# A change to a kernel

A Trainium2 kernel in raw Bass. Each change is traced through the code before it is run; then its result is given, and at the end why.

## The inputs

From the reference program:

~~~python
kernel_name = 'mk_conv_seq_d2_conv_nhwc256_r2_77eefb'
~~~

The reference program's inputs, by name, type and shape:

~~~text
x: float32 [2, 128, 128, 128]
L0_conv_n1_g: float32 [128]
L0_conv_n1_b: float32 [128]
L0_conv_n2_g: float32 [128]
L0_conv_n2_b: float32 [128]
L0_conv_w1: float32 [2, 8, 16, 16]
L0_conv_b1: float32 [2, 8, 16]
L0_conv_w2: float32 [2, 8, 16, 16]
L0_conv_b2: float32 [2, 8, 16]
L0_conv_mw1: float32 [128, 512]
L0_conv_mb1: float32 [512]
L0_conv_mw2: float32 [512, 128]
L0_conv_mb2: float32 [128]
L1_conv_n1_g: float32 [128]
L1_conv_n1_b: float32 [128]
L1_conv_n2_g: float32 [128]
L1_conv_n2_b: float32 [128]
L1_conv_w1: float32 [2, 8, 16, 16]
L1_conv_b1: float32 [2, 8, 16]
L1_conv_w2: float32 [2, 8, 16, 16]
L1_conv_b2: float32 [2, 8, 16]
L1_conv_mw1: float32 [128, 512]
L1_conv_mb1: float32 [512]
L1_conv_mw2: float32 [512, 128]
L1_conv_mb2: float32 [128]
~~~

## The kernel

This version passes the check below. Parts that the changes do not touch are left out, as marked.

~~~python
from contextlib import ExitStack
import numpy as np
import concourse.bass as bass
from concourse import mybir
F32 = mybir.dt.float32
F32R = mybir.dt.float32r
I32 = mybir.dt.int32
ALU = mybir.AluOpType
ACT = mybir.ActivationFunctionType
P = 128
IMAGES, LAYERS = 2, 2
# ... lines 12 to 18 stand in the diff
ROWS = 4
TILES = H // ROWS
TOK = ROWS * W
GROUP = 4
CGROUPS = C // GROUP
BATCHES = KWS // GROUP
UNITS = 2 * BATCHES + 2
# ... lines 26 to 30 left out
STEPS = [(layer, image) for layer in range(LAYERS) for image in range(IMAGES)]
LAG = 2
PAIRS = TILES // 2
RS = PAIRS + 1
Z_POOL = TILES - 2
BATCH = (2, 4, 4, 5, 5, 5, 4, 3)
# ... lines 37 to 41 left out
EVEN = KWS + 1
# ... lines 43 to 45 left out
SOON = 24
V_DVE = SOON // 2 + 2
V_ACT = CGROUPS - V_DVE
# ... lines 49 to 55 stand in the diff
HELD_BANK = (6, 7, 0, 2)
def row_of():
    h = np.arange(P)
    h[:HALF], h[HALF] = np.arange(1, HALF + 1), 0
    return h
def dft_constants():
    n = np.arange(P, dtype=np.float64)
    h = row_of().astype(np.float64)
    turn = 2 * np.pi / P
# ... lines 65 to 70 left out
    fh = np.concatenate([np.cos(turn * np.outer(h, k)), np.sin(turn * np.outer(h, k[1:-1]))], 1) * scale
    k_of = np.concatenate([k, -k[1:-1]])
    ih = np.concatenate([np.cos(turn * np.outer(k_of, h[:HALF + 1])),
                         np.sin(turn * np.outer(k_of, -h[HALF + 1:]))], 1) * scale
    de = 2 * np.stack([cos, -sin], 2)[:, :KWS]
    do = 2 * np.stack([-sin, -cos], 2)[:, :KWS]
# ... lines 77 to 86 stand in the diff
        self.eng, self.sem, self.base, self.trip, self.n = eng, sem, 0, None, 0
    def add(self, ins):
        ins.then_inc(self.sem, 1)
        self.n += 1
    def settle(self):
        at = self.base + self.n
        self.eng.wait_ge(self.sem, at if self.trip is None else self.trip * self.per + at)
    def enter(self, trip, per, first):
        self.base, self.n, self.trip, self.per = self.base + self.n - first * per, 0, trip, per
    def leave(self, end):
        assert self.n == self.per, self.n
        self.base, self.n, self.trip = self.base + end * self.per, 0, None
def afno(nc, x, consts, params, out):
    ctx = ExitStack()
    with ctx:
        top = [(nc.sbuf_base + 63) // 64 * 64]
        def at(name, shape, offset, dtype=F32):
            return nc.alloc_sbuf_tensor_at(name, shape, dtype, offset=offset)
        def size(shape):
            return int(np.prod(shape[1:])) * 4
        def sb(name, shape, dtype=F32):
            offset = top[0]
            top[0] = (offset + size(shape) + 31) // 32 * 32
            return at(name, shape, offset, dtype)
        def sem(name):
            return ctx.enter_context(nc.semaphore(name))
        work_at = top[0]
        first = sb("first", [P, H, C])
        work_end = top[0]
        arena_at = [0, 0]
        arena = [None, None]
        for i in range(2):
            arena_at[i] = top[0]
# ... lines 120 to 126 stand in the diff
        def spec_of(s):
            return spectra[(s + 1) % 2]
        def y_of(s):
            return columns_of[s % 2]
        def v_of(s):
            return paired[(s + 1) % 2]
        def resid_of(s):
            return arena[s % 2]
# ... lines 135 to 145 stand in the diff
        gain1 = sb("gain1", [P, C])
        columns = sb("columns", [P, 2 + CHUNKS])
        gain2, beta2, mb1 = columns[:, 0:1], columns[:, 1:2], columns[:, 2:]
        mb1f = sb("mb1f", [P, LAYERS, CHUNKS])
        stats = sb("stats", [P, 2, 4 * ROWS, 3])
        rstd = sb("rstd", [P, 2, 4 * ROWS])
# ... lines 152 to 156 left out
        mw1raw = at("mw1raw", [P, LATENT], xout_at + size([P, ROWS, C]))
        o = work_at
        gsb = at("gsb", [P, 2, GROUP, P], o); o += size(gsb.shape)
        usb = at("usb", [P, 2, GROUP, P], o); o += size(usb.shape)
# ... lines 161 to 167 stand in the diff
        o = work_at
        xnext = at("xnext", [P, 4, ROWS, C], o); o += size(xnext.shape)
        gz = at("gz", [P, 4, ROWS, C], o); o += size(gz.shape)
        hn = at("hn", [P, 2, ROWS, C], o); o += size(hn.shape)
        gel = at("gel", [P, 2, CHUNKS, TOK], o); o += size(gel.shape)
# ... lines 173 to 186 left out
        pva = at("pva", [P, PB * ROWS], o); o += size(pva.shape)
        pn0 = at("pn0", [P, PB * ROWS], o); o += size(pn0.shape)
        ps = ctx.enter_context(nc.psum_tensor("ps", [P, 8, 512], F32))
        between = nc.dram_tensor("between", [IMAGES, H, W, C], F32).ap()
        aside = nc.dram_tensor("aside", [IMAGES, TILES, W, ROWS, C], F32).ap()
# ... lines 192 to 197 stand in the diff
        s1_mm, a_act, a_dve = (sem(n) for n in ("s1_mm", "a_act", "a_dve"))
        s2_mm, m1_mm, m2_mm = sem("s2_mm"), sem("m1_mm"), sem("m2_mm")
        g_out, e_out, u_out, o_out, v_out, y_done = (
            sem(n) for n in ("g_out", "e_out", "u_out", "o_out", "v_out", "y_done"))
        t_edge, x_mm = sem("t_edge"), sem("x_mm")
        ih_mm, v_act, v_dve = sem("ih_mm"), sem("v_act"), sem("v_dve")
        mlp_w, mlp_b_mm, mlp_b = sem("mlp_w"), sem("mlp_b_mm"), sem("mlp_b")
        iw_mm, h2_done, rs_done = sem("iw_mm"), sem("h2_done"), sem("rs_done")
        iw_soon = sem("iw_soon")
        hn_done, t_mm, hi_out, lo_out = sem("hn_done"), sem("t_mm"), sem("hi_out"), sem("lo_out")
        f1_mm, gelu_out, f2_mm, x_out, mb2_done, z_new = (
            sem("f1_mm"), sem("gelu_out"), sem("f2_mm"), sem("x_out"), sem("mb2_done"), sem("z_new"))
        xn_in = [sem(f"xn_in{i}") for i in range(4)]
        x_st = [sem(f"x_st{i}") for i in range(2)]
        last_in, row0_in, row0_st = sem("last_in"), sem("row0_in"), sem("row0_st")
        early_st, late_st = sem("early_st"), sem("late_st")
        gz_st = [sem(f"gz_st{i}") for i in range(4)]
        resid_in = [sem(f"resid_in{i}") for i in range(3)]
        dve_own, pool_own = sem("dve_own"), sem("pool_own")
# ... lines 217 to 223 left out
        def transfers(sp, dram, tile, j, r, done, row0, store):
            last = isinstance(j, int) and 4 * j + r == TILES - 1
# ... lines 226 to 229 left out
            for far, near, signal in whole:
                sp.dma_start(far if store else near, near if store else far).then_inc(signal, 16)
        block = ctx.enter_context(nc.Block())
        def inverse_std(dve, chain, m2, v, y, t):
# ... lines 234 to 247 left out
            chain.add(dve.tensor_tensor(t, t, v, ALU.mult))
            chain.settle()
            chain.add(dve.scalar_tensor_tensor(y, t, 1.5, y, ALU.add, ALU.mult))
            chain.settle()
        def spectrum_of(n):
# ... lines 253 to 260 stand in the diff
        def zrow(s, h):
            return rows_of(s)[:, :, bass.ds(h, 1), :].rearrange("p t h e -> p t (h e)")
        RESID_IN = (16 * 4, 16 * 4, 16 * (TILES - 8))
        def by_row(tile):
            return tile.rearrange("p h (t e) -> p h t e", e=2)
        def ztile(s, h0):
            return rows_of(s)[:, :, bass.ds(h0, ROWS), :].rearrange("p t h e -> p h t e")
        def gains(g):
            return pairs(g).unsqueeze(1).to_broadcast([P, ROWS, C // 2, 2])
# ... lines 270 to 286 stand in the diff
                sp.dma_start(mw1raw[:, :], params[layer]["mw1"]).then_inc(raw_in, 16)
                sp.dma_start(columns[:, :], params[layer]["columns"]).then_inc(raw_in, 16)
            def load_mlp(layer):
                p = params[layer]
                sp.dma_start(mw2[:, layer], p["mw2"].rearrange("(m k) c -> k m c", m=CHUNKS)).then_inc(mlp_in, 16)
                sp.dma_start(mb2rep[:, :], p["mb2"].to_broadcast([P, C])).then_inc(mlp_in, 16)
            def load_first(b, a, n, h):
                sp.dma_start(first[:, a:a + n, :], rows(source[0], h, n)).then_inc(x_in[b], 16)
            at_row = [ROWS * sum(BATCH[:b]) for b in range(len(BATCH) + 1)]
            for b in range(len(BATCH)):
                lo, hi = at_row[b], at_row[b + 1]
                if lo <= HALF < hi:
                    load_first(b, lo, HALF - lo, lo + 1)
                    sp.dma_start(first[:, HALF, :], source[0][0]).then_inc(row0_in, 16)
                    load_first(b, HALF + 1, hi - HALF - 1, HALF + 1)
# ... lines 302 to 307 stand in the diff
            turns = sorted(range(TILES), key=lambda t: t if t < R_DVE else 2 * (t - R_DVE) + 1)
            for t in turns:
                if t < R_DVE:
                    sp.wait_ge(r_dve, t + 1)
                else:
                    sp.wait_ge(r_done, t - R_DVE + 1)
                sp.dma_start(aside[0, slot_of(t)], first[:, ROWS * t:ROWS * t + ROWS, :]).then_inc(
                    early_st if t < EARLY else late_st, 16)
            def put_aside(s, j, r):
                sp.wait_ge(r_done, R_POOL0 + TILES * s + 4 * j + r + 1)
                to = aside[(s + 1) % 2, bass.ds(4 * j + r, 1)].rearrange("t w h c -> w (t h) c")
                sp.dma_start(to, gz[:, r]).then_inc(gz_st[r], 16)
            for s, (layer, _) in enumerate(STEPS):
                last = s == len(STEPS) - 1
                if s:
                    for i in range(2):
                        sp.wait_ge(x_st[i], 16 * (TILES // 2 * s - i))
                    sp.wait_ge(row0_st, 16 * (s - 1))
                    for r in range(4):
                        sp.wait_ge(gz_st[r], 16 * (TILES // 4) * s)
                else:
                    sp.wait_ge(early_st, 16 * EARLY)
                    sp.wait_ge(late_st, 16 * (TILES - EARLY))
                if s % IMAGES == 0:
                    load_raw(layer)
                sp.wait_ge(y_done, (UNITS + 1) * (s + 1))
                if s % IMAGES == 0:
# ... lines 335 to 341 stand in the diff
                def load_last():
                    for r in (2, 3):
                        transfers(sp, source[s + 1], xlast[:, r - 2], TILES // 4 - 1, r, last_in, row0_in, False)
                def store(j, r):
                    sp.wait_ge(x_out, X_CREDIT + TILES * s + 4 * j + r + 1)
# ... lines 347 to 350 left out
                for n in range(TILES):
                    sp.wait_ge(ih_mm, CGROUPS * s + n + 1)
                    sp.dma_start(resid_of(s)[:, ROWS * n:ROWS * n + ROWS, :], aside[s % 2, n]).then_inc(
                        resid_in[min(n // 4, 2)], 16)
                if s:
                    sp.wait_ge(x_out, X_CREDIT + TILES * s)
# ... lines 357 to 379 left out
            for i in range(2):
                sp.wait_ge(x_st[i], 16 * (TILES // 2) * len(STEPS))
            sp.wait_ge(row0_st, 16 * len(STEPS))
        @block.tensor
# ... lines 384 to 394 stand in the diff
                    pe.wait_ge(a_act, cg + 1)
                elif cg % 2:
                    pe.wait_ge(a_dve, CGROUPS // 2 * (s - 1) + cg // 2 + 1)
                else:
                    pe.wait_ge(a_act, CGROUPS + CGROUPS // 2 * (s - 1) + cg // 2 + 1)
            def dft_w(s):
# ... lines 401 to 410 left out
                for cg in range(CGROUPS):
# ... lines 412 to 415 left out
                    for i in range(GROUP):
                        mm = pe.matmul(ps[:, 2 + cg % 4, P * i:P * i + P], rows_of(s)[:, (GROUP * cg + i) // 2, :, i % 2], FW,
                                       start=True, stop=True)
                    mm.then_inc(s1_mm, 1)
            def dft_h(s, n):
                g, q = spectrum_of(n), n % 2
                b = g // 2
                if g >= 2:
# ... lines 424 to 468 stand in the diff
                pe.wait_ge(x_out, X_CREDIT + TILES * s - (s > 0))
                dft_h(s, 0)
                for cg in (CGROUPS - 2, CGROUPS - 1):
                    evicted(s, cg)
# ... lines 473 to 496 stand in the diff
                mm.then_inc(x_mm, 1)
            def turned(s, cg):
                if cg > SOON + 3:
                    pe.wait_ge(v_act, V_ACT * s + cg // 2 + 1 + (cg - SOON - 3) // 2)
                elif cg % 2:
# ... lines 502 to 504 left out
            def first_pair(s, a, b):
# ... lines 506 to 512 left out
                for bank, m, h0 in ((6, DE, 0), (7, DO, H - ROWS)):
                    dst = ps[:, bank - (2 if a else 0), 0:ROWS * GROUP * (b - a)]
                    mm = pe.matmul(dst, m, v_of(s)[:, t, h0:h0 + ROWS, :], start=True, stop=True)
                mm.then_inc(iw_soon if a == 0 else iw_mm, 1)
            def idft_h(s):
                pe.wait_ge(y_done, (UNITS + 1) * (s + 1) - 1)
                for cg in range(CGROUPS):
                    if cg == CGROUPS // 2:
                        pe.wait_ge(y_done, (UNITS + 1) * (s + 1))
                    if cg >= 4:
                        turned(s, cg - 4)
                    for i in range(GROUP):
                        ch, q = place(GROUP * cg + i)
                        mm = pe.matmul(ps[:, cg % 4, P * i:P * i + P],
# ... lines 527 to 530 left out
            def mlp_bias(s):
                pe.wait_ge(raw_in, RAW_IN * (s // IMAGES + 1))
                for m in range(CHUNKS):
                    mm = pe.matmul(ps[:, 3, m:m + 1], mw1raw[:, P * m:P * m + P], beta2[:, 0:1],
                                   start=(m == 0), stop=(m == CHUNKS - 1), skip_group_check=True)
                mm.then_inc(mlp_b_mm, 1)
            def idft_w(s, p):
                pe.wait_ge(h2_done, TILES * s + 2 * p)
                even = v_of(s)[:, :, bass.ds(p * ROWS, ROWS), :]
                odd = v_of(s)[:, :, bass.ds(p * -ROWS + (H - ROWS), ROWS), :]
                pe.matmul(ps[:, 6], DE, even, start=True, stop=True)
                if isinstance(p, int) and p == PAIRS - 1:
                    dst = ps[:, 7].rearrange("p (t h e) -> p t h e", h=ROWS, e=2)
                    pe.matmul(dst[:, :, 1:], DO, odd[:, :, 1:], start=True, stop=True, skip_group_check=True)
                    mm = pe.matmul(dst[:, :, 0], DE, odd[:, :, 0], start=False, stop=True, skip_group_check=True)
                else:
                    mm = pe.matmul(ps[:, 7], DO, odd, start=True, stop=True)
                mm.then_inc(iw_mm, 1)
            def turn(s, n, r):
# ... lines 550 to 552 left out
                for i in range(ROWS):
                    mm = pe.transpose(ps[:, 4 + r % 2, P * i:P * i + P], hn[:, r % 2, i, :], IDENT)
                mm.then_inc(t_mm, 1)
            def products(layer, r, m, bank):
                h, l = mw1h[:, layer, P * m:P * m + P], mw1l[:, layer, P * m:P * m + P]
                pe.matmul(bank, h, hth[:, r % 2, :], start=True, stop=False)
                pe.matmul(bank, h, htl[:, r % 2, :], start=False, stop=False)
                pe.matmul(bank, l, hth[:, r % 2, :], start=False, stop=True).then_inc(f1_mm, 1)
# ... lines 561 to 567 stand in the diff
                    pe.wait_ge(gelu_out, CHUNKS * (TILES * s - 1) + m + 1)
                    for i in range(ROWS):
                        mm = pe.matmul(ps[:, HELD % 2, P * i:P * i + P], gel[:, HELD % 2, m, P * i:P * i + P],
                                       mw2[:, (s - 1) // IMAGES, m, :], start=(m == 0 and i == 0), stop=(m == CHUNKS - 1),
                                       skip_group_check=True)
                mm.then_inc(f2_mm, 1)
# ... lines 574 to 579 left out
            def fc2(s, n, r, m):
# ... lines 581 to 583 left out
                for i in range(ROWS):
                    mm = pe.matmul(ps[:, r % 2, P * i:P * i + P], gel[:, r % 2, m, P * i:P * i + P], mw2[:, s // IMAGES, m, :],
                                   start=(m == 0 and i == 0), stop=(m == CHUNKS - 1), skip_group_check=True)
                if m == CHUNKS - 1:
                    mm.then_inc(f2_mm, 1)
            def keep_warm(n, bank=2):
                for _ in range(n):
                    pe.matmul(ps[:, bank, 0:P], IDENT, FH, start=True, stop=True)
# ... lines 592 to 633 left out
            for s in range(len(STEPS)):
                if s % IMAGES == 0:
                    dc_bias(s // IMAGES)
                dft_w(s)
                filter_(s)
                idft_h(s)
# ... lines 640 to 653 stand in the diff
                act.wait_ge(m1_mm, UNITS * s + n + 1)
                src = ps[:, 2 + q].rearrange("p (j k) -> p j k", j=GROUP)
                act.copy(usb[:, q, 0:kws, 0:EVEN], src[:, 0:kws, 0:EVEN]).then_inc(e_out, 1)
            def o_relu(s, n, q, kws=GROUP, first=False):
                act.wait_ge(u_out, UNITS * s + n + 1)
                if not first:
                    act.wait_ge(m2_mm, UNITS * s + n - 1)
                dst = osb[:, q, 0:kws, :].rearrange("p j k -> p (j k)")
                src = usb[:, q, 0:kws, :].rearrange("p j k -> p (j k)")
                act.activation(dst, src, ACT.Relu, bias=b1v[:, q:q + 1]).then_inc(o_out, 1)
            def v_out_(s, cg, r):
                act.wait_ge(ih_mm, CGROUPS * s + cg + 1)
                evict_v(act.copy, s, cg, r).then_inc(v_act, 1)
            def normal(s, j, r, part):
# ... lines 668 to 672 left out
                for i in (2 * part, 2 * part + 1):
                    row = resid_of(s)[:, bass.ds(ROWS * n + i, 1), :].rearrange("p h c -> p (h c)")
                    ins = act.activation(hn[:, r % 2, i, :], row, ACT.Identity,
                                         bias=shift[:, r // 2, r % 2 * ROWS + i:r % 2 * ROWS + i + 1],
# ... lines 677 to 679 left out
            def hi(s, n, r):
                act.wait_ge(t_mm, TILES * s + n + 1)
                act.copy(hth[:, r % 2, :], ps[:, 4 + r % 2]).then_inc(hi_out, 1)
            def gelu(s, n, r, m):
# ... lines 684 to 686 left out
                act.activation(gel[:, r % 2, m, :], ps[:, 2 + m % 2], ACT.Gelu, bias=mb1f[:, s // IMAGES, m:m + 1]).then_inc(
                    gelu_out, 1)
            def gelu_held(s, m):
                act.wait_ge(f1_mm, CHUNKS * (TILES * s - 1) + m + 1)
                if m == 0:
                    act.wait_ge(f2_mm, TILES * s - 2)
# ... lines 693 to 706 stand in the diff
                    for i in range(ROWS):
                        h = t * ROWS + i
                        ins = act.activation(zrow(0, h), pairs(first[:, h, :]), ACT.Identity,
                                             bias=pnm[:, h:h + 1], scale=prs[:, h:h + 1])
                    ins.then_inc(z_act, 1)
            for s in range(len(STEPS)):
                if s:
# ... lines 714 to 722 stand in the diff
                else:
                    act.wait_ge(early_st, 16 * EARLY)
                for q in range(2):
# ... lines 726 to 745 stand in the diff
                batch(BATCHES - 1, last=True)
                if s:
                    gelu_held(s, 0)
                    gelu_held(s, 1)
                act.wait_ge(y_done, (UNITS + 1) * (s + 1))
# ... lines 751 to 788 left out
                    tile(TILES // 4 - 1, r)
        @block.vector
        def _(dve):
            own = Chain(dve, dve_own)
            def scale_spectral(n):
                dve.wait_ge(dc_mm, n + 1)
                own.add(dve.tensor_scalar(dcbias[:, :], ps[:, 7, 0:2], DC, None, ALU.mult))
                own.add(dve.tensor_scalar(betarow[0:1, :], betarow[0:1, :], DC, None, ALU.mult))
# ... lines 797 to 803 stand in the diff
                for i in range(ROWS - 2, -1, -2):
                    src = buf[:, bass.ds(row + i, 2), :].rearrange("p h c -> p c h")
                    ins = dve.bn_stats(to[:, i:i + 2, :].rearrange("p h k -> p (h k)"), src)
                return ins
            dve.nop().then_inc(x_out, X_CREDIT)
            def chain_step(b, k):
                n = ROWS * BATCH[b]
                own_rows = slice(ROWS * sum(BATCH[:b]), ROWS * sum(BATCH[:b]) + n)
# ... lines 812 to 832 left out
            for b in range(len(BATCH)):
# ... lines 834 to 837 left out
                for i in range(2 * BATCH[b]):
                    h = ROWS * t0 + 2 * i
                    src = first[:, h:h + 2, :].rearrange("p h c -> p c h")
# ... lines 841 to 850 left out
            for b in range(len(BATCH)):
                t0 = sum(BATCH[:b])
                for t in range(t0 + PRO_POOL[b], t0 + BATCH[b] - PRO_ACT[b]):
                    for i in range(ROWS):
                        h = ROWS * t + i
                        ins = dve.tensor_scalar(zrow(0, h), pairs(first[:, h, :]), pst[:, h, 1:2], prs[:, h:h + 1],
# ... lines 857 to 865 stand in the diff
                    own.add(dve.tensor_copy(ps[:, 7, C:2 * C], gain1[:, :]))
                    dve.wait_ge(z_dve, Z_DVE0)
# ... lines 868 to 876 left out
                dve.tensor_tensor(first[:, h, :], first[:, h, :], tmp, ALU.add).then_inc(r_dve, 1)
            def combine(s, n, q, kws=GROUP):
                dve.wait_ge(e_out, UNITS * s + n + 1)
                odd = ps[:, 2 + q].rearrange("p (j k) -> p j k", j=GROUP)[:, 0:kws, EVEN:]
                u = usb[:, q, 0:kws, :]
                ops = (ALU.add, ALU.subtract) if kws > 1 else (ALU.subtract, ALU.add)
# ... lines 883 to 894 stand in the diff
                if kws == 1 or isinstance(b, int) and b == 0:
                    edge = yedge[:, 0 if kws > 1 else 1, :, :, q].rearrange("p r c -> p c r")
                    ins = dve.tensor_tensor(edge, v[:, :, 0], cl[:, :, 0], ALU.subtract)
                    if kws == 1:
                        ins.then_inc(y_done, 1)
                        return
                    own.add(ins)
                    dst, v, cl = y_of(s)[:, q, :, 2:2 * GROUP], v[:, :, 1:], cl[:, :, 1:]
                else:
                    dst = y_of(s)[:, q, :, bass.ds(2 * GROUP * b, 2 * GROUP)]
                v, cl = (t.rearrange("p c j r -> p c (j r)") for t in (v, cl))
                dve.tensor_tensor(dst, v, cl, ALU.subtract).then_inc(y_done, 1)
            def edges(s):
                dve.wait_ge(y_done, (UNITS + 1) * s + 4)
# ... lines 909 to 916 left out
            def edges_out(s):
                dve.wait_ge(x_mm, s + 1)
                dst = y_of(s)[:, :, :, 0:2].rearrange("p q c r -> p r q c")
                src = ps[:, 6, 0:2 * C].rearrange("p (r c q) -> p r q c", r=2, q=2)
                for r in range(2):
                    ins = dve.tensor_scalar(dst[:, r], src[:, r], 0.5, None, ALU.mult)
                ins.then_inc(y_done, 1)
# ... lines 924 to 936 left out
            def first_sums(s, a, b):
                t = slice(GROUP // 2 * a, GROUP // 2 * b)
                top, low = (by_row(resid_of(s)[:, ROWS * e:ROWS * e + ROWS, :])[:, :, t] for e in range(2))
                even, odd = (ps[:, bank - (2 if a else 0), 0:ROWS * GROUP * (b - a)].rearrange(
# ... lines 941 to 997 left out
            for s in range(len(STEPS)):
                last = s == len(STEPS) - 1
# ... lines 1000 to 1002 left out
                if s == 0:
                    for t in range(R_DVE):
                        residual(t)
# ... lines 1006 to 1038 stand in the diff
                        v_out_(s, 4 * j + r, r)
                if s % IMAGES == 0:
                    split_weights(s)
# ... lines 1042 to 1049 left out
                def pair(i, h):
# ... lines 1051 to 1076 left out
                    if nxt:
                        for e in range(2):
                            dve.wait_ge(xn_in[2 * h + e], 16 * ((TILES // 4 - h) * s + i))
                            rows_ = slice((2 + e) * ROWS, (3 + e) * ROWS)
# ... lines 1081 to 1269 left out
    params = [{n: given(f"L{layer}_{n}", a) for n, a in laid_out(layer).items()} for layer in range(LAYERS)]
# ... lines 1271 to 1274 left out
~~~

## The check

Each version is built for the chip and then run in the instruction-level simulator with its race detector on. The run must end, and the outputs must be finite and agree with the reference within bounds. A version can fail by a data race, a semaphore race, a deadlock, NaN or inf, wrong values, a read of memory that it has not written, or a refusal by the build. The simulator fills memory that was never written with NaN and refuses most reads of bytes that still belong to an earlier tile. The race detector takes semaphore waits and drains, with what follows from them, as order. Queue order serves between TensorE's matmuls and transposes, except in the row-tile case below; on another engine it does not order a compute instruction's write after an earlier compute instruction's read, whatever the distance. It also counts as data races, when nothing orders them, two engines on one PSUM bank and 32-partition quadrant, reads included; two matmuls from different row tiles of one tiling mode into one bank and quadrant; and two Pool instructions in which different Q7 cores both read or both write the same 16 partitions, the cores being counted from each operand's start partition. A wait on an engine's compute instruction covers its earlier compute instructions. Most reads of SBUF or PSUM bytes last written under another tensor's name are refused, padding included.

## Change 1, to the kernel above

~~~diff
--- before.py
+++ after.py
@@ -12,7 +12,8 @@
 H = W = C = 128
 HALF = C // 2
 BLOCK = 16
-BLOCKS = HALF // BLOCK
+QUART = HALF // 2
+BLOCKS = QUART // BLOCK
 LATENT = 4 * C
 CHUNKS = LATENT // P
 KWS = W // 2
@@ -49,7 +50,9 @@
 R_POOL0 = TILES - R_DVE
 ROW0_BATCH = 4
 Z_DVE0 = TILES - sum(PRO_ACT) - sum(PRO_POOL)
-SPEC_IN = 16 * 6
+SPEC_IN, VEC_IN = 16 * 13, 16 * 5
+PAIRED = UNITS // 2
+EDGE_PAIR = 4
 RAW_IN = MLP_IN = 16 * 2
 X_CREDIT = 2
 HELD = TILES - 1
@@ -77,10 +80,10 @@
     for d in (de, do):
         d[:, 0, 0], d[:, 0, 1] = cos[:, 0], cos[:, KWS]
     reverse = (k_of[:, None] % P == -k_of[None] % P).astype(np.float64)
-    block = (np.arange(P) % HALF) // BLOCK
+    block = (np.arange(P) % QUART) // BLOCK
     mask = (block[:, None] == np.arange(BLOCKS)[None]).astype(np.float64)
     parts = [fw.reshape(P, P), fh, ih, de.reshape(P, P).T, do.reshape(P, P).T, np.eye(P), reverse]
-    sign = np.where(np.arange(P) < HALF, 1.0, -1.0)[:, None]
+    sign = np.where(np.arange(P) % HALF < QUART, 1.0, -1.0)[:, None]
     return np.concatenate([*parts, mask, sign * mask, -sign * mask], 1).astype(np.float32)
 class Chain:
     def __init__(self, eng, sem):
@@ -120,7 +123,7 @@
             arena[i] = sb(f"arena{i}", [P, H, C])
         flat = [a[:, :, :].rearrange("p h c -> p (h c)") for a in arena]
         paired = [a.rearrange("p (t h e) -> p t h e", h=H, e=2) for a in flat]
-        spectra = [a.rearrange("p (k a b d) -> p k a b d", a=2, b=2, d=HALF) for a in flat]
+        spectra = [a.rearrange("p (k a g b d) -> p k a g b d", a=2, g=2, b=2, d=QUART) for a in flat]
         columns_of = [a.rearrange("p (q c k) -> p q c k", q=2, c=HALF) for a in flat]
         def rows_of(s):
             return paired[s % 2]
@@ -135,11 +138,13 @@
         cst = sb("cst", [P, CONSTS])
         FW, FH, IH, DE, DO, IDENT, REVERSE = (cst[:, i * P:(i + 1) * P] for i in range(7))
         mask = cst[:, 7 * P:].rearrange("p (s b) -> p s b", s=3)
-        w1s = sb("w1s", [P, 2, 2, 2, HALF])
-        w2s = sb("w2s", [P, 2, 2, HALF])
+        w1s = sb("w1s", [P, 2, 2, 2, QUART])
+        w2s = sb("w2s", [P, 2, 2, QUART])
+        swapped = sb("swapped", [P, 3, 2])
         wraw = sb("wraw", [P, 2, 2, 2, BLOCK])
         vectors = sb("vectors", [P, 4, 2])
-        gain64, beta64, b1v, dcbias = (vectors[:, i, :] for i in range(4))
+        b1v, dcbias = vectors[:, 2, :], vectors[:, 3, :]
+        gain64, beta64 = ((vectors[:, i, 0:1], swapped[:, i, 1:2]) for i in range(2))
         b2rep = sb("b2rep", [P, 2, 2, HALF])
         b2cols = sb("b2cols", [P, 2, HALF, 2])
         betarow = sb("betarow", [P, C])
@@ -161,7 +166,6 @@
         osb = at("osb", [P, 2, GROUP, P], o); o += size(osb.shape)
         vsb = at("vsb", [P, 2, HALF, GROUP, 2], o); o += size(vsb.shape)
         csb = at("csb", [P, 2, HALF, GROUP, 2], o); o += size(csb.shape)
-        nyq = at("nyq", [P, 2, P], o); o += size(nyq.shape)
         yedge = at("yedge", [P, 2, 2, HALF, 2], o); o += size(yedge.shape)
         tedge = at("tedge", [P, 2, 2, C], o); o += size(tedge.shape)
         assert o <= work_at + EARLY * size([P, ROWS, C])
@@ -192,6 +196,7 @@
         cst_in, mask_in = sem("cst_in"), sem("mask_in")
         x_in = [sem(f"x_in{b}") for b in range(len(BATCH))]
         spec_in, gain_in, raw_in, mlp_in = sem("spec_in"), sem("gain_in"), sem("raw_in"), sem("mlp_in")
+        vec_in = sem("vec_in")
         spec_built, dc_mm, spec_done = sem("spec_built"), sem("dc_mm"), sem("spec_done")
         st_pro, z_dve, z_act, z_pool, gz_done, r_done, r_dve = (
             sem(n) for n in ("st_pro", "z_dve", "z_act", "z_pool", "gz_done", "r_done", "r_dve"))
@@ -253,8 +258,8 @@
             return n if isinstance(n, int) and n < 2 else n - 2
         def place(c):
             return c % HALF, c // HALF
-        def evict_a(copy, s, q, cg, r):
-            dst = spec_of(s)[:, :, q, :, bass.ds(GROUP * cg, GROUP)]
+        def evict_a(copy, s, q, g, cg, r):
+            dst = spec_of(s)[:, :, q, g ^ q, :, bass.ds(GROUP * cg, GROUP)]
             return copy(dst, ps[:, 2 + r].rearrange("p (i k r) -> p k r i", i=GROUP, r=2))
         def pairs(row):
             return row.rearrange("p (t e) -> p t e", e=2)
@@ -270,17 +275,27 @@
         def evict_v(copy, s, cg, r):
             n = GROUP // 2
             return copy(v_of(s)[:, bass.ds(n * cg, n), :, :], ps[:, r].rearrange("p (t e h) -> p t h e", t=n, e=2))
+        def load_weights(eng, p):
+            for g in range(2):
+                for r in range(2):
+                    own_rows = slice(HALF * g + QUART * r, HALF * g + QUART * (r + 1))
+                    turn = slice(None, None, -1 if r else 1)
+                    for w, q0, q1, h in ((1, 0, 2, g), (0, 0, 1, g), (0, 1, 2, 1 - g)):
+                        given_rows = slice(QUART * h, QUART * (h + 1))
+                        eng.dma_start(wraw[own_rows, w, :, q0:q1], p["blocks"][given_rows, w, turn, q0:q1]).then_inc(
+                            spec_in, 16)
+            b2 = p["b2"].unsqueeze(0).to_broadcast([P, 2, 2, HALF])
+            eng.dma_start(b2rep[:, :, :, :], b2).then_inc(spec_in, 16)
         @block.sync
         def _(sp):
-            def load_spectral(layer):
+            def load_vectors(layer):
                 p = params[layer]
-                sp.dma_start(wraw[0:HALF], p["blocks"][0:HALF]).then_inc(spec_in, 16)
-                for j in range(2):
-                    sp.dma_start(wraw[HALF:, :, j], p["blocks"][HALF:, :, 1 - j]).then_inc(spec_in, 16)
-                sp.dma_start(vectors[:, 0:3, :], p["vectors"]).then_inc(spec_in, 16)
-                b2 = p["b2"].unsqueeze(0).to_broadcast([P, 2, 2, HALF])
-                sp.dma_start(b2rep[:, :, :, :], b2).then_inc(spec_in, 16)
-                sp.dma_start(betarow[0:1, :], p["n1_b"]).then_inc(spec_in, 16)
+                halves = p["vectors"].rearrange("(r g i) v q -> g r i v q", r=2, g=2)
+                for g in range(2):
+                    own_rows = slice(HALF * g, HALF * (g + 1))
+                    sp.dma_start(vectors[own_rows, 0:3, :], halves[g]).then_inc(vec_in, 16)
+                    sp.dma_start(swapped[own_rows, :, :], halves[1 - g]).then_inc(vec_in, 16)
+                sp.dma_start(betarow[0:1, :], p["n1_b"]).then_inc(vec_in, 16)
             def load_gain(layer):
                 sp.dma_start(gain1[:, :], params[layer]["n1_g"].to_broadcast([P, C])).then_inc(gain_in, 16)
             def load_raw(layer):
@@ -302,6 +317,7 @@
                 else:
                     load_first(b, lo, hi - lo, lo + (lo < HALF))
             sp.dma_start(cst[:, :CONSTS - MASKS], consts[:, :CONSTS - MASKS]).then_inc(cst_in, 16)
+            load_vectors(0)
             load_gain(0)
             def slot_of(t):
                 return 2 * t if t < TILES // 2 else 2 * (TILES - 1 - t) + 1
@@ -335,7 +351,8 @@
                     load_mlp(layer)
                 if not last and STEPS[s + 1][0] != layer:
                     load_gain(layer + 1)
-                    load_spectral(layer + 1)
+                    load_weights(sp, params[layer + 1])
+                    load_vectors(layer + 1)
                 def load(j, r):
                     sp.wait_ge(r_done, R_POOL0 + TILES * s + 4 * j + r - 3)
                     transfers(sp, source[s + 1], xnext[:, r], j, r, xn_in[r], row0_in, False)
@@ -384,11 +401,14 @@
         def _(pe):
             def dc_bias(n):
                 pe.wait_ge(spec_built, n + 1)
+                pe.wait_ge(vec_in, VEC_IN * (n + 1))
                 if n:
                     pe.wait_ge(h2_done, TILES * IMAGES * n)
                 for q in range(2):
-                    mm = pe.matmul(ps[:, 7, q:q + 1], w1s[0:HALF, 0, q].rearrange("p r c -> p (r c)"),
-                                   beta64[0:HALF, q:q + 1], start=(q == 0), stop=True, skip_group_check=True)
+                    for g in range(2):
+                        rows_, cols = slice(HALF * g, HALF * g + QUART), slice(HALF * (g ^ q), HALF * (g ^ q) + HALF)
+                        mm = pe.matmul(ps[cols, 7, q:q + 1], w1s[rows_, 0, q].rearrange("p r c -> p (r c)"),
+                                       beta64[q][rows_], start=(q == 0), stop=True, skip_group_check=True)
                 mm.then_inc(dc_mm, 1)
             def evicted(s, cg):
                 if s == 0:
@@ -424,45 +444,53 @@
                     pe.wait_ge(g_out, 2 * BATCHES * s + g - 1)
                 for i in range(GROUP):
                     mm = pe.matmul(ps[:, q, P * i:P * i + P],
-                                   spec_of(s)[:, GROUP * b + i, q].rearrange("p r c -> p (r c)"), FH,
+                                   spec_of(s)[:, GROUP * b + i, q].rearrange("p g r c -> p (g r c)"), FH,
                                    start=True, stop=True)
                 mm.then_inc(s2_mm, 1)
-            def mix1(s, n):
-                g, q = spectrum_of(n), n % 2
-                alone = n in (2, 3)
+            def mix1(s, p):
+                alone = p == 1
                 if not alone:
-                    pe.wait_ge(g_out, 2 * BATCHES * s + g + 1)
-                if n >= 2:
-                    pe.wait_ge(u_out, UNITS * s + n - 1)
-                def both(dst, src, w_even, w_odd, start):
-                    pe.matmul(dst[:, :, 0:EVEN], w_even, src[:, :, 0:EVEN], start=start, stop=True,
-                              skip_group_check=True)
-                    return pe.matmul(dst[:, :, EVEN:], w_odd, src[:, :, EVEN:], start=False, stop=True,
-                                     skip_group_check=True)
-                even, odd = (w1s[:, i, q].rearrange("p r c -> p (r c)") for i in range(2))
+                    pe.wait_ge(g_out, 2 * BATCHES * s + spectrum_of(2 * p + 1) + 1)
+                if p:
+                    pe.wait_ge(u_out, UNITS * s + 2 * p)
+                def quarters(j0, j1, depth, k0, k1, kind, start):
+                    for q in range(2):
+                        for g in range(2):
+                            own_rows = slice(HALF * g + depth[0], HALF * g + depth[1])
+                            cols = slice(HALF * (g ^ q), HALF * (g ^ q) + HALF)
+                            dst = ps[cols, 2 + q].rearrange("p (j k) -> p j k", j=GROUP)[:, 0:j1 - j0] if alone else \
+                                ps[cols, 2 + q].rearrange("p (j k) -> p j k", j=GROUP)[:, j0:j1]
+                            mm = pe.matmul(dst[:, :, k0:k1], w1s[own_rows, kind, q].rearrange("p r c -> p (r c)"),
+                                           gsb[own_rows, q, j0:j1, k0:k1], start=start, stop=True, skip_group_check=True)
+                    return mm
                 if alone:
-                    dst = ps[:, 2 + q, 0:P].rearrange("p (j k) -> p j k", j=1)
-                    mm = both(dst, nyq[HALF:P, q].rearrange("p (j k) -> p j k", j=1), odd[HALF:P], even[HALF:P], True)
-                else:
-                    dst = ps[:, 2 + q].rearrange("p (j k) -> p j k", j=GROUP)
-                    src = gsb[:, q]
-                    if g >= 2:
-                        mm = both(dst, src, even, odd, True)
-                    else:
-                        both(dst[:, 1:], src[:, 1:], even, odd, True)
-                        both(dst[:, 0:1], src[0:HALF, 0:1], even[0:HALF], odd[0:HALF], False)
+                    quarters(0, 1, (QUART, HALF), 0, EVEN, 1, True)
+                    mm = quarters(0, 1, (QUART, HALF), EVEN, P, 0, False)
+                elif p:
+                    quarters(0, GROUP, (0, HALF), 0, EVEN, 0, True)
+                    mm = quarters(0, GROUP, (0, HALF), EVEN, P, 1, False)
+                else:
+                    quarters(1, GROUP, (0, HALF), 0, EVEN, 0, True)
+                    quarters(1, GROUP, (0, HALF), EVEN, P, 1, False)
+                    quarters(0, 1, (0, QUART), 0, EVEN, 0, False)
+                    quarters(0, 1, (0, QUART), EVEN, P, 1, False)
+                    for q in range(2):
                         mm = pe.matmul(ps[:, 2 + q, 0:1], IDENT, dcbias[:, q:q + 1], start=False, stop=True,
                                        skip_group_check=True)
-                mm.then_inc(m1_mm, 1)
-            def mix2(s, n):
-                q, kws = n % 2, 1 if n in (2, 3) else GROUP
-                pe.wait_ge(o_out, UNITS * s + n + 1)
-                if n >= 2:
-                    pe.wait_ge(v_out, UNITS * s + n - 1)
-                for i in range(kws):
-                    mm = pe.matmul(ps[:, 4 + q, P * i:P * i + P], osb[:, q, i, :],
-                                   w2s[:, q].rearrange("p r c -> p (r c)"), start=True, stop=True)
-                mm.then_inc(m2_mm, 1)
+                mm.then_inc(m1_mm, 2)
+            def mix2(s, p):
+                kws = 1 if p == 1 else GROUP
+                if p >= 2:
+                    pe.wait_ge(v_out, UNITS * s + 2 * p - 2)
+                for q in range(2):
+                    pe.wait_ge(o_out, UNITS * s + 2 * p + q + 1)
+                    for i in range(kws):
+                        for g in range(2):
+                            own_rows = slice(HALF * g, HALF * (g + 1))
+                            at_ = 2 * HALF * 2 * q + HALF * i
+                            mm = pe.matmul(ps[:, 4 + 2 * (p % 2) + g, at_:at_ + HALF], osb[own_rows, q, i, :],
+                                           w2s[own_rows, q].rearrange("p r c -> p (r c)"), start=True, stop=True)
+                mm.then_inc(m2_mm, 2)
             def filter_(s):
                 for cg in (CGROUPS // 2 - 2, CGROUPS // 2 - 1):
                     evicted(s, cg)
@@ -473,24 +501,28 @@
                 dft_h(s, 1)
                 pe.wait_ge(spec_done, 1 + s // IMAGES)
                 mix1(s, 0)
-                soon = 4
-                for n in range(UNITS):
-                    if n + 1 < UNITS:
-                        mix1(s, n + 1)
-                    if soon < UNITS and (n == 0 or n >= 2):
-                        dft_h(s, soon)
-                        soon += 1
-                    if n == UNITS - 2 and not s:
-                        keep_warm(2, 6)
-                    if n == UNITS - 1 and not s:
-                        keep_warm(7, 6)
-                    if n >= UNITS - 2 and s:
-                        fc1_held(s, n - UNITS + 2)
-                    mix2(s, n)
-                    if n == 5:
+                for q in range(2):
+                    dft_h(s, 4 + q)
+                for p in range(PAIRED):
+                    if p + 1 < PAIRED:
+                        mix1(s, p + 1)
+                    if p == EDGE_PAIR + 1:
+                        pe.wait_ge(y_done, (UNITS + 1) * s + 2 * EDGE_PAIR + 2)
+                    mix2(s, p)
+                    if p == EDGE_PAIR:
                         edges(s)
+                    if p and p + 2 < PAIRED:
+                        for q in range(2):
+                            dft_h(s, 2 * p + 4 + q)
+                if s:
+                    fc1_held(s, 0)
+                    fc1_held(s, 1)
+                else:
+                    pe.wait_ge(v_out, UNITS * s + UNITS - 2)
+                    keep_warm(8, 6)
             def edges(s):
                 pe.wait_ge(t_edge, s + 1)
+                pe.wait_ge(v_out, UNITS * s + 2 * EDGE_PAIR)
                 for i, m in enumerate((REVERSE, IDENT)):
                     mm = pe.matmul(ps[:, 6, 0:2 * C], m, tedge[:, i].rearrange("p k c -> p (k c)"),
                                    start=(i == 0), stop=(i == 1))
@@ -561,7 +593,7 @@
             def fc1_held(s, m):
                 if m == 0:
                     pe.wait_ge(lo_out, TILES * s)
-                    pe.wait_ge(y_done, (UNITS + 1) * s + 7)
+                    pe.wait_ge(v_out, UNITS * s + UNITS - 2)
                 products((s - 1) // IMAGES, HELD, m, ps[:, HELD_BANK[m]])
             def fc2_held(s):
                 for m in range(CHUNKS):
@@ -640,14 +672,12 @@
                 mlp(s)
         @block.scalar
         def _(act):
-            def a_out(s, q, j, r):
-                act.wait_ge(s1_mm, CGROUPS * s + CGROUPS // 2 * q + 4 * j + r + 1)
-                evict_a(act.copy, s, q, 4 * j + r, r).then_inc(a_act, 1)
+            def a_out(s, q, g, j, r):
+                act.wait_ge(s1_mm, CGROUPS * s + CGROUPS // 2 * q + CGROUPS // 4 * g + 4 * j + r + 1)
+                evict_a(act.copy, s, q, g, 4 * j + r, r).then_inc(a_act, 1)
             def g_copy(s, n, q, first=False):
                 act.wait_ge(s2_mm, 2 * BATCHES * s + spectrum_of(n) + 1)
-                if first:
-                    act.copy(nyq[HALF:P, q], ps[HALF:P, q, 0:P])
-                else:
+                if not first:
                     act.wait_ge(m1_mm, UNITS * s + n - 1)
                 act.copy(gsb[:, q].rearrange("p j k -> p (j k)"), ps[:, q]).then_inc(g_out, 1)
             def e_copy(s, n, q, kws=GROUP):
@@ -693,14 +723,7 @@
                 act.activation(gel[:, HELD % 2, m, :], ps[:, HELD_BANK[m]], ACT.Gelu,
                                bias=mb1f[:, (s - 1) // IMAGES, m:m + 1]).then_inc(gelu_out, 1)
             act.dma_start(cst[:, CONSTS - MASKS:], consts[:, CONSTS - MASKS:]).then_inc(mask_in, 16)
-            p = params[0]
-            act.dma_start(wraw[0:HALF], p["blocks"][0:HALF]).then_inc(spec_in, 16)
-            for j in range(2):
-                act.dma_start(wraw[HALF:, :, j], p["blocks"][HALF:, :, 1 - j]).then_inc(spec_in, 16)
-            act.dma_start(vectors[:, 0:3, :], p["vectors"]).then_inc(spec_in, 16)
-            b2 = p["b2"].unsqueeze(0).to_broadcast([P, 2, 2, HALF])
-            act.dma_start(b2rep[:, :, :, :], b2).then_inc(spec_in, 16)
-            act.dma_start(betarow[0:1, :], p["n1_b"]).then_inc(spec_in, 16)
+            load_weights(act, params[0])
             for b in range(len(BATCH)):
                 act.wait_ge(st_pro, b + 1)
                 for t in range(sum(BATCH[:b + 1]) - PRO_ACT[b], sum(BATCH[:b + 1])):
@@ -714,9 +737,10 @@
                     act.wait_ge(x_out, X_CREDIT + TILES * s - 1)
                     act.wait_ge(mb2_done, TILES * s)
                 for q in range(2):
-                    with act.Fori(0, CGROUPS // 8) as j:
-                        for r in ((0, 2) if s else range(4)):
-                            a_out(s, q, j, r)
+                    for g in range(2):
+                        with act.Fori(0, CGROUPS // 16) as j:
+                            for r in ((0, 2) if s else range(4)):
+                                a_out(s, q, g, j, r)
                 if s:
                     for r in range(4):
                         act.wait_ge(gz_st[r], 16 * (TILES // 4) * s)
@@ -726,20 +750,22 @@
                     g_copy(s, q, q, first=True)
                 for q in range(2):
                     e_copy(s, q, q)
+                for q in range(2):
                     o_relu(s, q, q, first=True)
                 for q in range(2):
                     e_copy(s, 2 + q, q, kws=1)
-                    o_relu(s, 2 + q, q, kws=1)
-                    if q == 0:
-                        g_copy(s, 4, 0)
+                o_relu(s, 2, 0, kws=1)
+                for q in range(2):
+                    g_copy(s, 4 + q, q)
+                o_relu(s, 3, 1, kws=1)
                 def batch(b, last=False):
                     n = 2 * b + 2
-                    g_copy(s, n + 1, 1)
-                    e_copy(s, n, 0)
+                    for q in range(2):
+                        e_copy(s, n + q, q)
                     o_relu(s, n, 0)
                     if not last:
-                        g_copy(s, n + 2, 0)
-                    e_copy(s, n + 1, 1)
+                        for q in range(2):
+                            g_copy(s, n + 2 + q, q)
                     o_relu(s, n + 1, 1)
                 with act.Fori(1, BATCHES - 1) as b:
                     batch(b)
@@ -797,7 +823,7 @@
                 for q in range(2):
                     for kind in range(2):
                         t = w1s[:, kind, q].rearrange("p r c -> p (r c)")
-                        own.add(dve.tensor_scalar(t, t, gain64[:, q:q + 1], None, ALU.mult))
+                        own.add(dve.tensor_scalar(t, t, gain64[q], None, ALU.mult))
                 own.settle()
                 dve.nop().then_inc(spec_done, 1)
             def bn(buf, row, to):
@@ -857,9 +883,9 @@
                                                 ALU.subtract, ALU.mult)
                     ins.then_inc(z_dve, 1)
             scale_spectral(0)
-            def a_out(s, q, j, r):
-                dve.wait_ge(s1_mm, CGROUPS * s + CGROUPS // 2 * q + 4 * j + r + 1)
-                evict_a(dve.tensor_copy, s, q, 4 * j + r, r).then_inc(a_dve, 1)
+            def a_out(s, q, g, j, r):
+                dve.wait_ge(s1_mm, CGROUPS * s + CGROUPS // 2 * q + CGROUPS // 4 * g + 4 * j + r + 1)
+                evict_a(dve.tensor_copy, s, q, g, 4 * j + r, r).then_inc(a_dve, 1)
             def residual(t):
                 if t == 0:
                     dve.wait_ge(gain_in, 16)
@@ -883,12 +909,14 @@
                 dve.tensor_tensor(u[:, :, EVEN:], u[:, :, 1:KWS], odd, ops[1])
                 ins = dve.tensor_tensor(u[:, :, 1:KWS], u[:, :, 1:KWS], odd, ops[0])
                 ins.then_inc(u_out, 1)
-            def shrink(s, n, b, q, kws=GROUP):
+            def shrink(s, n, b, q, odd, kws=GROUP):
                 dve.wait_ge(m2_mm, UNITS * s + n + 1)
-                bias = b2cols[:, q].unsqueeze(2).to_broadcast([P, HALF, kws, 2])
                 v, cl = vsb[:, q, :, 0:kws], csb[:, q, :, 0:kws]
-                src = ps[:, 4 + q, 0:P * kws].rearrange("p (j r c) -> p c j r", j=kws, r=2)
-                dve.tensor_tensor(v, src, bias, ALU.add).then_inc(v_out, 1)
+                bias = b2cols[:, q].rearrange("p (g i) r -> p g i r", g=2).unsqueeze(3).to_broadcast([P, 2, QUART, kws, 2])
+                at_ = GROUP * HALF * q
+                src = ps[:, 4 + 2 * odd:6 + 2 * odd, at_:at_ + HALF * kws].rearrange(
+                    "p g (j r i) -> p g i j r", j=kws, r=2)
+                dve.tensor_tensor(v.rearrange("p (g i) j r -> p g i j r", g=2), src, bias, ALU.add).then_inc(v_out, 1)
                 dve.wait_ge(v_out, UNITS * s + n + 1)
                 own.add(dve.tensor_scalar(cl, v, -LAM, LAM, ALU.max, ALU.min))
                 own.settle()
@@ -1006,33 +1034,37 @@
                     dve.wait_ge(r_done, R_POOL0)
                 else:
                     for q in range(2):
-                        with dve.Fori(0, CGROUPS // 8) as j:
-                            for r in (1, 3):
-                                a_out(s, q, j, r)
+                        for g in range(2):
+                            with dve.Fori(0, CGROUPS // 16) as j:
+                                for r in (1, 3):
+                                    a_out(s, q, g, j, r)
                         if q == 0 and s % IMAGES == 0:
                             scale_spectral(s // IMAGES)
                 combine(s, 0, 0)
                 combine(s, 1, 1)
-                shrink(s, 0, 0, 0)
-                combine(s, 2, 0, kws=1)
-                shrink(s, 1, 0, 1)
-                combine(s, 3, 1, kws=1)
-                shrink(s, 2, BATCHES, 0, kws=1)
-                combine(s, 4, 0)
-                shrink(s, 3, BATCHES, 1, kws=1)
+                for q in range(2):
+                    combine(s, 2 + q, q, kws=1)
+                    shrink(s, q, 0, q, 0)
+                for q in range(2):
+                    combine(s, 4 + q, q)
+                    shrink(s, 2 + q, BATCHES, q, 1, kws=1)
                 edges(s)
-                def batch(b, last=False):
+                def batch(b, odd, last=False):
                     for q in range(2):
-                        if not (last and q):
-                            combine(s, 2 * b + 3 + q, 1 - q)
-                        shrink(s, 2 * b + 2 + q, b, q)
-                batch(1)
-                edges_out(s)
-                with dve.Fori(2, BATCHES - 1) as b:
-                    own.enter(b, 2, 2)
-                    batch(b)
-                own.leave(BATCHES - 1)
-                batch(BATCHES - 1, last=True)
+                        if not last:
+                            combine(s, 2 * b + 4 + q, q)
+                        shrink(s, 2 * b + 2 + q, b, q, odd)
+                        if isinstance(b, int) and b + 1 == EDGE_PAIR and q == 0:
+                            edges_out(s)
+                for b in range(1, EDGE_PAIR):
+                    batch(b, (b + 1) % 2)
+                with dve.Fori(EDGE_PAIR // 2, BATCHES // 2 - 1) as i:
+                    own.enter(i, 4, EDGE_PAIR // 2)
+                    for h in range(2):
+                        batch(2 * i + h, 1 - h)
+                own.leave(BATCHES // 2 - 1)
+                batch(BATCHES - 2, 1)
+                batch(BATCHES - 1, 0, last=True)
                 dve.wait_ge(y_done, (UNITS + 1) * (s + 1))
                 with dve.Fori(0, SOON // 4) as j:
                     for r in (1, 3):
~~~

### Trace

1. Hunks in order.
 - Constants: QUART=32, BLOCKS=2, SPEC_IN=208, VEC_IN=80, PAIRED=17, EDGE_PAIR=4. With KWS=64, BATCHES=16 and UNITS=34.
 - dft_constants: mask and sign are regrouped by quarters.
 - Buffers: `spectra` gains a g axis, w1s and w2s shrink, `swapped` is new, gain64 and beta64 become pairs of columns, nyq goes.
 - Semaphore vec_in is new. evict_a targets group `g ^ q`.
 - load_weights and load_vectors replace load_spectral and the old ACT loads.
 - dc_bias becomes four matmuls into bank 7. mix1 and mix2 are rebuilt by pairs: mix1 in banks 2 and 3, mix2 in banks 4 to 7.
 - filter_, edges and fc1_held get new order and waits.
 - ACT and DVE loops are reordered, and shrink reads two banks.

2. Load counts. load_weights issues 2·2·3+1 = 13 transfers, matching `SPEC_IN = 16 * 13`. load_vectors issues 2·2+1 = 5, matching VEC_IN. Each sub-block of wraw is written for both w and both q ranges: w=1 takes q 0:2 from h=g, w=0 takes q=0 from g and q=1 from 1−g. All 128 rows are covered.

3. Who waits for vectors, swapped and betarow? PE: `pe.wait_ge(vec_in, VEC_IN * (n + 1))`. DVE's scale_spectral waits on dc_mm, which follows that wait. ACT's b1v read follows u_out, which DVE raises after scale_spectral. The reads are ordered. For layer 1 the reload follows the sync queue's `y_done` wait for the whole step, which is after the last o_relu.

4. Load shapes. `halves[g]` is [2,32,3,2] against a destination of [64,3,2], and `turn` is a reversed slice. Element counts agree. Whether the builder accepts unequal ranks or a negative slice is not shown by any printed line, so this stays a residual build risk and nothing rests on it.

5. dc_bias, run by hand. `rows_, cols = slice(HALF * g, HALF * g + QUART), slice(HALF * (g ^ q), HALF * (g ^ q) + HALF)`:
 - q=0, g=0: stationary rows 0–31, output partitions 0–63, bank 7 column 0.
 - q=0, g=1: rows 64–95, output 64–127, column 0.
 - q=1, g=0: rows 0–31, output 64–127, column 1.
 - q=1, g=1: rows 64–95, output 0–63, column 1.
 All have K=32 and M=64, so one tiling mode. The second and third write bank 7, quadrants 2 and 3, from row tiles 0 and 64. The first and fourth do the same in quadrants 0 and 1. Is there a wait between them? The loop contains only `pe.matmul`, with the increment after it. Queue order is the only order. The Trainium skill's PSUM page says different row tiles may not access one PSUM bank at the same time and that software must synchronise them; it reports that such writes of one tiling mode into one bank × quadrant collide, with silently wrong sums at one or two columns. Disjoint columns do not help. The old code had one row tile, rows 0–63, for both q. This is an unordered pair on every run.

6. Does mix1 do the same? There q selects the bank: `ps[cols, 2 + q]`. For q=1, g=0 always gives output 64–127 and g=1 always gives 0–63, so within one bank a quadrant keeps one row group. The 32-row and 64-row calls have different tiling modes. In pair 1 the rows become 32–63 and 96–127, another row tile than pair 0's 32-row calls, but `pe.wait_ge(u_out, UNITS * s + 2 * p)` lies between and follows e_copy and combine of those banks. mix1 is clean.

7. mix2 row tiles. The bank is `4 + 2 * (p % 2) + g`, so row groups 0 and 64 have separate banks. at_ = 256q+64i, at most 448+64 = 512, which fits the bank. shrink's `at_ = GROUP * HALF * q` is 256q and matches, with (j r i) being 4·2·32.

8. Bank reuse by mix2. Pair p waits v_out ≥ 2p−2, the reads of pair p−2 on the same banks. Pair 1 takes banks 6 and 7 for the first time: does it overwrite the gain in `ps[:, 7, C:2 * C]` or dcbias's source early? It waits o_out 3, after u_out 3, which DVE issues after the residuals and scale_spectral. That closes it.

9. Edges. After mix2(4), edges waits v_out 8, which is pair 3's reads of bank 6. mix2(5) waits y_done 10: units 0 to 8 give nine, edges_out gives the tenth, placed after q=0 of batch(3), whose shrink is unit 8. Combines of 8 and 9 run in batch(2), so mix2(4) can issue and no cycle forms.

10. Tail. fc1_held uses banks 6 and 7 after v_out ≥ 32. Pair 15, units 30 and 31, is the last odd pair, and those are the 31st and 32nd counts, so this closes. keep_warm has the same wait.

11. First trips of the queues. mix1(1) needs u_out 2 from combines 0 and 1, fed by m1_mm=2. g_copy 4 needs s2_mm 3, issued before the loop, and m1_mm 3, met when pair 1 raises it to 4; that also protects the Nyquist rows of gsb now that nyq is gone. Middle batches: ACT's e_copy of units n and n+1 precedes the g copies of n+2 and n+3, whose m1_mm wait is already met. In the DVE loop, i from 2 to 6 makes b = 4 to 13, with 4 own increments per trip; 14 and 15 follow outside. No deadlock is seen.

12. Weighing. The certain fault is step 5: two row tiles write one bank and quadrant in dc_bias, before the first filter, with nothing but queue order. A build refusal of the load shapes would come earlier but has no supporting line. The forecast is a data race on PSUM bank 7.

Verdict before the run: it fails with a data race (chance of passing: 17 in 100).

### Result

The version failed with a data race.

~~~text
PsumBankConflict: PSUM bank conflict (core 0): PE WRITE(ps) and the earlier PE WRITE(ps) both use PSUM bank 7, partitions 64-95, and nothing orders them: the earlier instruction is PE instruction #2 and engine PE is only synchronized with PE instructions through #0. PSUM collision: two Tensor Engine matmuls from different row tiles (stationary operands at SBUF partitions 64 and 0, tiling mode 32x64) write the same PSUM bank quadrant (partitions 64-127 and 64-127) without ordering. The PE array runs different row tiles of one tiling mode concurrently; on trn2 this is NRT error 1004 (PSUM_COLLISION) at 4 or more fp32 columns per matmul and silently wrong sums at 1-2 columns.
Prior Instruction I-1251 :  PE Matmult out=[dt.float32@ps_set+265728:[[4096, 64], [1, 1]]] in=[dt.float32@vectors_57_set+514:[[8, 32], [1, 1]], dt.float32@w1s_53_set+16384:[[256, 32], [1, 64]]] start_tensor_calc=True stop_tensor_calc=True tile_size=(32, 64) tile_position=(64, 64) 
Current Instruction I-1252 :  PE Matmult out=[dt.float32@ps_set+265729:[[4096, 64], [1, 1]]] in=[dt.float32@swapped_55_set+3:[[6, 32], [1, 1]], dt.float32@w1s_53_set+64:[[256, 32], [1, 64]]] start_tensor_calc=False stop_tensor_calc=True tile_size=(32, 64) tile_position=(0, 64) 
  F
~~~

## Trying a fix

Step 5 found this fault. The message's pair is q=0, g=1 (row tile 64, column 0, PE #2) and q=1, g=0 (row tile 0, column 1), both on bank 7, partitions 64-127. The two q passes need a completion wait between them. A separate semaphore leaves `dc_mm` counts unchanged.

~~~diff
--- before.py
+++ after.py
@@ -197,5 +197,5 @@
         x_in = [sem(f"x_in{b}") for b in range(len(BATCH))]
         spec_in, gain_in, raw_in, mlp_in = sem("spec_in"), sem("gain_in"), sem("raw_in"), sem("mlp_in")
-        vec_in = sem("vec_in")
+        vec_in, dc_half = sem("vec_in"), sem("dc_half")
         spec_built, dc_mm, spec_done = sem("spec_built"), sem("dc_mm"), sem("spec_done")
         st_pro, z_dve, z_act, z_pool, gz_done, r_done, r_dve = (
@@ -410,4 +410,7 @@
                         mm = pe.matmul(ps[cols, 7, q:q + 1], w1s[rows_, 0, q].rearrange("p r c -> p (r c)"),
                                        beta64[q][rows_], start=(q == 0), stop=True, skip_group_check=True)
+                    if q == 0:
+                        mm.then_inc(dc_half, 1)
+                        pe.wait_ge(dc_half, n + 1)
                 mm.then_inc(dc_mm, 1)
             def evicted(s, cg):
~~~

The increment sits on the last q=0 matmul, so the wait covers both before q=1 writes. Inside one pass the two row tiles write disjoint quadrants. Each quadrant still gets its start from q=0, and q=1 finds column 1 clear and overwrites it. `dc_half` rises once per layer, matching `n + 1`, and cannot deadlock. The remaining risk is a second fault in the reordered filter, since the run stopped at the third PE matmul. Chance of passing: 72 in 100.

The patched version failed with a data race.

~~~text
RaceCondition: Single-core race (core 0)
WRITE(usb_71) without proper synchronization with prior op READ(usb_71) which is Activation instruction #119, but this WRITE is only synchronized with Activation instructions through #118.
Prior Instruction I-8311 : ACT Activation wait:S[u_out]>=1 out=[dt.float32@osb_72_set:[[1024, 128], [1, 512]]] in=[dt.float32@usb_71_set:[[1024, 128], [1, 512]], dt.float32@vectors_57_set+4:[[8, 128], [1, 1]], 1, 0] func=ActivationFunctionType.Relu  update:S[o_out]++1
Current Instruction I-8315 : ACT TensorCopy wait:S[m1_mm]>=3 out=[dt.float32@usb_71_set:[[1024, 128], [1, 65]]] in=[dt.float32@ps_set+1024:[[4096, 128], [1, 65]]]  update:S[e_out]++1
~~~

### A second try, on top of the first

The PSUM fault is gone; another that it hid shows. The current write is `e_copy(s, 2, 0, kws=1)` into usb half 0, and the prior read is `o_relu(s, 0, 0, first=True)`, ACT #119, which raises `o_out` to 1. The old PE loop issued mix1(n+1) after mix2(n-1), whose `o_out` wait carried the relu's completion through `m1_mm`. Now `mix1(s, p + 1)` precedes `mix2(s, p)`, so `m1_mm` for pair p carries only the relus of pair p-2, while `e_copy` overwrites what pair p-1 reads. ACT queue order does not cover a write after a read. Every unit from 2 on needs `o_out` at n-1. Placing that wait in `e_copy` serves the unrolled and looped calls alike and leaves the pairing on PE intact.

~~~diff
--- before.py
+++ after.py
@@ -685,4 +685,6 @@
                 act.copy(gsb[:, q].rearrange("p j k -> p (j k)"), ps[:, q]).then_inc(g_out, 1)
             def e_copy(s, n, q, kws=GROUP):
+                if not (isinstance(n, int) and n < 2):
+                    act.wait_ge(o_out, UNITS * s + n - 1)
                 act.wait_ge(m1_mm, UNITS * s + n + 1)
                 src = ps[:, 2 + q].rearrange("p (j k) -> p j k", j=GROUP)
~~~

Before `e_copy` of unit n, ACT has already issued the relu of unit n-2, so `o_out` reaches n-1 with no new cycle. Units 0 and 1 stay exempt. The other halves checked hold: gsb by `m1_mm`, osb by `m2_mm`, banks 2 and 3 by `u_out`, banks 4 to 7 by `v_out`, and vsb and csb by the own chain of the shrink between. The risk is wrong values or a hidden line later in the step. Chance of passing: 73 in 100.

The patched version passed the check.

The run confirms both waits together, in the simulator and not on a chip; the `o_out` hunk was never run alone. The patch cures both faults and keeps the pairing, but gives up overlap between the q passes and between `o_relu` and the next `e_copy`. "Every unit from 2 on needs `o_out` at n-1" and "carries only the relus of pair p-2" are too strong: from pair 2 on, mix1's `g_out` wait already covers the q=0 relu of pair p-1.

## Why change 1 failed

The check decides the first fault: queue order serves between TensorE's matmuls, except between two from different row tiles of one tiling mode into one bank and quadrant. The PSUM page of the Trainium skill agrees that such writes to one bank and quadrant collide. Before the change, both q used one row tile, rows 0 to 63. The two row tiles within one q share the bank but not a quadrant; the vendor text on that page forbids the bank, while its measured collisions are per quadrant.

On a chip the first fault would do harm: each matmul is one column wide, where page and message report silently wrong sums.

The second fault falls under the check's rule that queue order on an engine other than TensorE does not order a write after an earlier read.

The trace in hindsight. The forecast was right, and step 5 decided it. Recounts agree: 13 and 5 transfers, `v_out` 8 and 32, `y_done` 10, DVE b = 4 to 13 with 4 own increments per trip. Step 4 left load shapes open; the build and the runs settle that they were accepted. One place was not traced: ACT's `e_copy` overwrites `usb[:, q]` after `o_relu` of the previous pair reads it. From pair 2 on, mix1's `g_out` wait covers the q=0 `o_relu`, which precedes the `g_copy` calls, but not the q=1 one, which follows them, and pair 1 has no such wait. The first run stopped at `dc_bias`; the run of the first try showed this second fault, in pair 1. The patched version closes it with the `o_out` wait.

To carry over. When a matmul is split into blocks by partition group, list for each PSUM bank and quadrant which stationary start partitions write it; two different row tiles of one tiling mode there need a completion wait or a drain between them, even on disjoint columns. When work is regrouped into pairs, list again which wait orders each buffer's overwrite after its last read.
